# A change to a kernel

A Trainium2 kernel in Tile for eight cores. Each change is traced through the code before it is run; then its result is given, and at the end why.

## The inputs

From the reference program:

~~~python
kernel_name = 'mk_flamingo_gated_d1_seqx_r8_9386bf'
~~~

The reference program's inputs, by name, type and shape, before any split over the cores:

~~~text
x: bfloat16 [64, 64, 256]
ctx_1024: bfloat16 [64, 64, 128]
g_xattn: bfloat16 [1]
g_ffn: bfloat16 [1]
L0_xattn_Wq: bfloat16 [256, 256]
L0_xattn_bq: bfloat16 [256]
L0_xattn_Wk: bfloat16 [128, 256]
L0_xattn_bk: bfloat16 [256]
L0_xattn_Wv: bfloat16 [128, 256]
L0_xattn_bv: bfloat16 [256]
L0_xattn_Wkv_dca: bfloat16 [128, 512]
L0_xattn_bkv_dca: bfloat16 [512]
L0_xattn_qn_w: bfloat16 [16]
L0_xattn_qn_b: bfloat16 [16]
L0_xattn_kn_w: bfloat16 [16]
L0_xattn_kn_b: bfloat16 [16]
L0_xattn_kn_dca_w: bfloat16 [16]
L0_xattn_kn_dca_b: bfloat16 [16]
L0_xattn_Wo: bfloat16 [256, 256]
L0_xattn_bo: bfloat16 [256]
L0_ffn_gate_weight: bfloat16 [8, 256]
L0_ffn_w_gate: bfloat16 [8, 176, 256]
L0_ffn_w_up: bfloat16 [8, 176, 256]
L0_ffn_w_down: bfloat16 [8, 256, 176]
L0_ffn_sw_gate: bfloat16 [352, 256]
L0_ffn_sw_up: bfloat16 [352, 256]
L0_ffn_sw_down: bfloat16 [256, 352]
~~~

## The kernel

This version passes the check below. Lines that stand in the diff are not repeated here, as marked.

~~~python
import numpy as np
import ml_dtypes
from concourse import mybir
BF = mybir.dt.bfloat16
F32 = mybir.dt.float32
I32 = mybir.dt.int32
ACT = mybir.ActivationFunctionType
OP = mybir.AluOpType
AX = mybir.AxisListType
CORES = ("core_a", "core_b", "hbm")
WSZ = 880 + 512
def input_shard_spec():
    return {
        "x": (CORES, None, None),
        "ctx_1024": (CORES, None, None),
        "L0_ffn_w_gate": (CORES, None, None),
        "L0_ffn_w_up": (CORES, None, None),
        "L0_ffn_w_down": (CORES, None, None),
        "L0_ffn_sw_gate": (CORES, None),
        "L0_ffn_sw_up": (CORES, None),
        "L0_ffn_sw_down": (None, CORES),
    }
def _bf(a):
    return np.ascontiguousarray(a.astype(np.float32)).astype(ml_dtypes.bfloat16)
def _consts():
    ident = np.eye(128)
    j = np.arange(128) % 64
    ind = np.zeros((128, 128))
    ind[0] = j < 48
    ind[1] = j >= 48
    ones = np.zeros((128, 128))
    ones[0] = 1.0
    mask = np.stack([j < 48, j >= 48], 1).astype(np.float32)
    p = np.arange(128)
    tab = np.zeros((128, 10))
    tab[:, 0], tab[:, 1] = 1.0, 0.25
    for par in range(2):
        on = ((p // 16) % 2 == par).astype(np.float32)
        for i, sc in enumerate([4.0, 1.0, 4.0, 1.0]):
            tab[:, 2 + 4 * par + i] = sc * on
    pack = np.concatenate([ind, ones, mask, tab], 1)
    neg = np.zeros((2, 16, 2, 16, 2, 64))
    keys = np.arange(64)
    for ih in range(2):
        for jj in range(16):
            for w in range(2):
                neg[ih, jj, w, jj, ih, (keys >= 48) == (w == 1)] = -1.0
    return _bf(ident), _bf(pack), _bf(neg.reshape(64, 2048))
def kernel(tc, ins, outs):
    nc = tc.nc
    out = outs[0]
    x, ctx = ins["x"], ins["ctx_1024"]
    W = {k[3:]: v for k, v in ins.items() if k.startswith("L0_")}
    c_id, c_pk, c_ng = _consts()
    d_id = nc.inline_tensor(c_id, name="kident")
    d_pk = nc.inline_tensor(c_pk, name="kpack")
    d_ng = nc.inline_tensor(c_ng, name="kneg")
    cw_dram = nc.dram_tensor("cw_scratch", [2, 2048], BF)
    with (
        tc.sbuf_pool(name="wp", bufs=1) as wp,
        tc.sbuf_pool(name="ap", bufs=1) as ap,
        tc.sbuf_pool(name="sp", bufs=2) as sp,
        tc.psum_pool(name="pm", bufs=1) as pm,
    ):
        def a2():
            return pm.tile([128, 2, 512], F32, name="a2", tag="a2", bufs=3)
        def tpt():
            return pm.tile([128, 1024], BF, name="tp", tag="tp", bufs=1)
        def tpf():
            return pm.tile([128, 512], F32, name="tpf", tag="tp", bufs=1)
        def act_():
            return pm.tile([128, 1024], BF, name="ac", tag="ac", bufs=1)
        def acf():
            return pm.tile([128, 512], F32, name="acf", tag="ac", bufs=1)
        x_sb = ap.tile([128, 4, 256], BF, name="x_sb")
        xr = x[:, :, :].rearrange("(t b) s d -> (b s) t d", b=2)
        c_sb = ap.tile([128, 4, 128], BF, name="c_sb")
        identt = wp.tile([128, 128], BF, name="ident")
        ident = identt[:]
        wkv = wp.tile([128, 2, 512], BF, name="wkv")
        wq = wp.tile([128, 2, 256], BF, name="wq")
        pk = wp.tile([128, 268], BF, name="pk")
        ind, ones, maskc = pk[:, 0:128], pk[:, 128:256], pk[:, 256:258]
        nc.sync.dma_start(out=x_sb[:, 0:2, :], in_=xr[:, 0:2, :])
        nc.scalar.dma_start(out=c_sb[:], in_=ctx[:, :, :].rearrange("(t b) s d -> (b s) t d", b=2))
        nc.gpsimd.dma_start(out=identt[:], in_=d_id[:, :])
        nc.sync.dma_start(out=wkv[:, 0, 0:256], in_=W["xattn_Wk"][:, :])
        nc.scalar.dma_start(out=wkv[:, 1, :], in_=W["xattn_Wkv_dca"][:, :])
        nc.sync.dma_start(out=wkv[:, 0, 256:512], in_=W["xattn_Wv"][:, :])
# ... lines 90 to 95 stand in the diff
        nc.vector.memset(eps_hd[:], 16e-6)
        ball = wp.tile([128, 16, 3, 16], BF, name="ball")
        nc.vector.memset(ball[:], 0.0)
        bo = wp.tile([128, 256], BF, name="bo")
        nc.vector.memset(bo[:], 0.0)
        ctxm = ap.tile([128, 2, 8, 64], BF, name="ctxm")
        nc.vector.memset(ctxm[:], 0.0)
        nc.gpsimd.dma_start(out=ball[0:1, 0:8, 1:3, :], in_=W["xattn_bk"][:].rearrange("(o h t d) -> o h t d", o=1, h=8, t=2))
        nc.gpsimd.dma_start(out=ball[0:1, 8:16, 1:3, :], in_=W["xattn_bv"][:].rearrange("(o h t d) -> o h t d", o=1, h=8, t=2))
        bd = W["xattn_bkv_dca"][:].rearrange("(o t h d) -> o t h d", o=1, t=2, h=16)
        nc.gpsimd.dma_start(out=ball[1:2, :, 1, :], in_=bd[:, 0, :, :])
        nc.gpsimd.dma_start(out=ball[0:1, :, 0, :], in_=W["xattn_bq"][:].rearrange("(o h d) -> o h d", o=1, h=16))
        nc.gpsimd.dma_start(out=pk[:], in_=d_pk[:, :])
        nc.gpsimd.dma_start(out=ball[1:2, :, 2, :], in_=bd[:, 1, :, :])
        raw = wp.tile([128, 6], BF, name="raw")
# ... lines 111 to 118 stand in the diff
            nc.sync.dma_start(out=wn1[:, m, :], in_=W["ffn_" + a][0, 0:128, :])
            nc.sync.dma_start(out=wn2[0:48, m, :], in_=W["ffn_" + a][0, 128:176, :])
            nc.sync.dma_start(out=wn2[48:92, m, :], in_=W["ffn_" + b][:, :])
        wdn = wp.tile([128, 2, 220], BF, name="wdn")
        nc.sync.dma_start(out=wdn[:, :, 0:176], in_=W["ffn_w_down"][0, :, :].rearrange("(k p) f -> p k f", p=128))
        nc.sync.dma_start(out=wdn[:, :, 176:220], in_=W["ffn_sw_down"][:, :].rearrange("(k p) f -> p k f", p=128))
        gw = wp.tile([8, 256], BF, name="gw")
        nc.sync.dma_start(out=gw[:], in_=W["ffn_gate_weight"][:, :])
        wo = wp.tile([128, 2, 256], BF, name="wo")
        for c in range(2):
            nc.sync.dma_start(out=wo[64 * c:64 * c + 64, :, :], in_=W["xattn_Wo"][128 * c:128 * c + 128, :].rearrange("(k p) n -> p k n", p=64))
        negsel = wp.tile([64, 2048], BF, name="negsel")
        nc.gpsimd.dma_start(out=negsel[:], in_=d_ng[:, :])
        gb = wp.tile([128, 2], BF, name="gb")
        nc.gpsimd.dma_start(out=gb[:, 0:1], in_=ins["g_xattn"][:].partition_broadcast(128))
        nc.gpsimd.dma_start(out=gb[:, 1:2], in_=ins["g_ffn"][:].partition_broadcast(128))
        nc.gpsimd.dma_start(out=bo[0:1, :], in_=W["xattn_bo"][:].rearrange("(o n) -> o n", o=1))
        maxT = ap.tile([64, 4, 64], BF, name="maxT")
        vaug = ap.tile([128, 8, 8, 34], BF, name="vaug")
        mkf = wp.tile([128, 2], F32, name="mkf")
        nc.gpsimd.tensor_copy(out=mkf[:], in_=maskc)
        for i in range(2):
            nc.gpsimd.tensor_copy(
# ... lines 142 to 307 stand in the diff
                for bb in range(2):
                    for i in range(4):
                        b, ih, im = 2 * t + bb, i // 2, i % 2
                        nc.tensor.matmul(
# ... lines 312 to 323 stand in the diff
            for c in range(2):
                for bb in range(2):
                    for par in range(2):
                        for i in range(4):
                            b, ih, im = 2 * t + bb, i // 2, i % 2
                            nc.tensor.matmul(
# ... lines 330 to 350 stand in the diff
                c, im, par = hh // 4, (hh // 2) % 2, hh % 2
                for bb in range(2):
                    for ih in range(2):
                        nc.tensor.matmul(
                            s[64 * bb:64 * bb + 64, ih, hh * 34:hh * 34 + 34],
# ... lines 356 to 361 stand in the diff
            cn = sp.tile([128, 2, 2, 8, 16], BF, name="cn", tag="cn")
            for w in range(2):
                nc.vector.tensor_tensor(
                    out=cn[:, w, :, :, :], in0=v[:, :, :, 16 * w:16 * w + 16],
# ... lines 366 to 372 stand in the diff
                for w in range(2):
                    nc.tensor.matmul(s[:, k * 128:(k + 1) * 128], lhsT=cn[:, w, k, :, :].rearrange("p a b -> p (a b)"), rhs=ident, start=(w == 0), stop=(w == 1))
            nc.scalar.copy(out=ctxT[:, :, t * 128:(t + 1) * 128], in_=s[:, 0:256].rearrange("p (k n) -> p k n", k=2))
            nc.tensor.matmul(s[:, 256:512], lhsT=ones, rhs=bo[:], start=True, stop=False)
            for k in range(2):
                nc.tensor.matmul(s[:, 256:512], lhsT=ctxT[:, k, t * 128:(t + 1) * 128], rhs=wo[:, k, :], start=False, stop=(k == 1))
            nc.vector.scalar_tensor_tensor(out=x1[:, t, :], in0=s[:, 256:512], scalar=tg[:, 0:1], in1=x_sb[:, t, :], op0=OP.mult, op1=OP.add)
        x2T = ap.tile([128, 2, 512], BF, name="x2T")
        xlT = ap.tile([128, 2, 512], BF, name="xlT")
        cwb = ap.tile([128, 2, 8, 256], BF, name="cwb")
        def rsqrt_newton(r, v, eps):
            vh = sp.tile([128, 2], F32, name="vh", tag="vh")
            ve = sp.tile([128, 2], F32, name="ve", tag="ve")
            t = sp.tile([128, 2], F32, name="nt_", tag="nt_")
            nc.vector.tensor_scalar(out=ve[:], in0=v, scalar1=eps, scalar2=None, op0=OP.add)
            nc.vector.tensor_scalar(out=vh[:], in0=ve[:], scalar1=-0.5, scalar2=None, op0=OP.mult)
            nc.vector.tensor_scalar(out=r.bitcast(I32), in0=ve[:].bitcast(I32), scalar1=1, scalar2=None, op0=OP.arith_shift_right)
            nc.vector.tensor_scalar(out=r.bitcast(I32), in0=r.bitcast(I32), scalar1=-1, scalar2=0x5F3759DF, op0=OP.mult, op1=OP.add)
            for _ in range(3):
                nc.vector.tensor_tensor(out=t[:], in0=r, in1=r, op=OP.mult)
                nc.vector.tensor_tensor(out=t[:], in0=t[:], in1=vh[:], op=OP.mult)
# ... lines 394 to 400 stand in the diff
                last_exp.append(nc.scalar.activation(out=rs[:], in_=rs[:], func=ACT.Exp, scale=-0.5))
            else:
                rsqrt_newton(rs[:], mv[:, :, 1], 1e-5)
            ps, pl = tpt(), act_()
            for i in range(2):
                t = 2 * h + i
                xh = sp.tile([128, 256], BF, name="xh", tag="xh")
                nc.vector.tensor_scalar(out=xh[:], in0=x1[:, t, :], scalar1=mv[:, i, 0:1], scalar2=rs[:, i:i + 1], op0=OP.subtract, op1=OP.mult)
                for k in range(2):
                    nc.tensor.transpose(ps[:, k * 256 + i * 128:k * 256 + (i + 1) * 128], xh[:, k * 128:(k + 1) * 128], ident)
                xf = sp.tile([128, 256], F32, name="xf", tag="xf")
                nc.gpsimd.tensor_scalar(out=xf[:], in0=x1[:, t, :], scalar1=mv[:, i, 0:1], scalar2=rs[:, i:i + 1], op0=OP.subtract, op1=OP.mult)
                xl = sp.tile([128, 256], BF, name="xl", tag="xl")
                nc.gpsimd.tensor_tensor(out=xl[:], in0=xf[:], in1=xh[:], op=OP.subtract)
                for k in range(2):
                    nc.tensor.transpose(pl[:, k * 256 + i * 128:k * 256 + (i + 1) * 128], xl[:, k * 128:(k + 1) * 128], ident)
            nc.vector.tensor_copy(out=x2T[:, :, h * 256:(h + 1) * 256], in_=ps[:, 0:512].rearrange("p (k n) -> p k n", k=2))
            nc.scalar.copy(out=xlT[:, :, h * 256:(h + 1) * 256], in_=pl[:, 0:512].rearrange("p (k n) -> p k n", k=2))
        def route(h):
            lg = tpf()
            for i in range(2):
                t = 2 * h + i
                n = 0
                for src in (x2T, xlT):
                    for k in range(2):
                        nc.tensor.matmul(lg[:, i * 8:i * 8 + 8], lhsT=src[:, k, t * 128:(t + 1) * 128], rhs=gwT[:, k, :], start=(n == 0), stop=(n == 3))
                        n += 1
            lgv = lg[:, 0:16].rearrange("p (t e) -> p t e", e=8)
            sh = [128, 2, 8]
            m8 = sp.tile(sh, F32, name="m8", tag="m8")
            for i in range(2):
                nc.vector.max(out=m8[:, i, :], in_=lgv[:, i, :])
            ls = sp.tile(sh, F32, name="ls", tag="ls")
            nc.vector.tensor_tensor(out=ls[:], in0=lgv, in1=m8[:, :, 0:1].broadcast_to(sh), op=OP.subtract)
            mk = sp.tile(sh, F32, name="mk", tag="mk")
            nc.vector.tensor_tensor(out=mk[:], in0=lgv, in1=m8[:, :, 1:2].broadcast_to(sh), op=OP.is_ge)
            th = sp.tile(sh, F32, name="th", tag="th")
            nc.scalar.activation(out=th[:], in_=ls[:], func=ACT.Tanh, scale=0.5)
            den = sp.tile(sh, F32, name="den", tag="den")
            nc.vector.tensor_scalar(out=den[:], in0=th[:], scalar1=-1.0, scalar2=1.0, op0=OP.mult, op1=OP.add)
            nc.vector.reciprocal(out=den[:], in_=den[:])
            ee = sp.tile(sh, F32, name="ee", tag="ee")
            nc.vector.scalar_tensor_tensor(out=ee[:], in0=th[:], scalar=1.0, in1=den[:], op0=OP.add, op1=OP.mult)
            zz = sp.tile([128, 2], F32, name="zz", tag="zz")
            nc.vector.tensor_reduce(out=zz[:], in_=ee[:], axis=AX.X, op=OP.add)
            em = sp.tile(sh, F32, name="em", tag="em")
            nc.vector.tensor_tensor(out=em[:], in0=ee[:], in1=mk[:], op=OP.mult)
            z2 = sp.tile([128, 2], F32, name="z2", tag="z2")
            nc.vector.tensor_reduce(out=z2[:], in_=em[:], axis=AX.X, op=OP.add)
            nc.vector.scalar_tensor_tensor(out=z2[:], in0=zz[:], scalar=1e-20, in1=z2[:], op0=OP.mult, op1=OP.add)
            nc.vector.reciprocal(out=z2[:], in_=z2[:])
            cw = sp.tile(sh, BF, name="cw", tag="cw")
            nc.vector.tensor_tensor(out=cw[:], in0=em[:], in1=z2[:].unsqueeze(2).broadcast_to(sh), op=OP.mult)
            cwp = tpt()
            for i in range(2):
                nc.tensor.transpose(cwp[0:8, i * 128:(i + 1) * 128], cw[:, i, :], ident)
            cwT = sp.tile([8, 256], BF, name="cwT", tag="cwT")
# ... lines 458 to 471 stand in the diff
        route(0)
        ln2(1)
        route(1)
        hT = ap.tile([128, 2, 8, 2, 256], BF, name="hT")
        accs = []
        def gate_up(h, n, ps):
            e0, second = 2 * (n // 2), n % 2
            f, off = (92, 128) if second else (128, 0)
            for m in range(2):
                for j in range(2):
                    for k in range(2):
                        o = (2 * m + k) * 220 + off
                        nc.tensor.matmul(ps[0:f, m, j * 256:(j + 1) * 256], lhsT=every_w[:, e0 + j, o:o + f], rhs=x2T[:, k, h * 256:(h + 1) * 256], start=(k == 0), stop=(k == 1))
            sg = sp.tile([128, 512], BF, name="sg", tag="sg")
            nc.scalar.activation(out=sg[0:f, :], in_=ps[0:f, 0, :], func=ACT.Silu)
            nc.vector.tensor_tensor(out=hT[0:f, h, n, :, :].rearrange("p j n -> p (j n)"), in0=sg[0:f, :], in1=ps[0:f, 1, :], op=OP.mult)
        def down(h, n):
            e0, second = 2 * (n // 2), n % 2
            f, r, off = (92, 48, 1136) if second else (128, 128, 880)
            nc.vector.tensor_tensor(out=hT[0:r, h, n, :, :], in0=hT[0:r, h, n, :, :], in1=cwb[0:r, h, e0:e0 + 2, :], op=OP.mult)
            for j in range(2):
                for i in range(2):
                    nc.tensor.matmul(
                        accs[h][:, i * 256:(i + 1) * 256], lhsT=hT[0:f, h, n, j, i * 128:(i + 1) * 128],
                        rhs=every_w[0:f, e0 + j, off:off + 256], start=(n == 0 and j == 0 and i == 0),
                        stop=(n == 7 and j == 1 and i == 1), skip_group_check=True,
                    )
        mine = ap.tile([128, 4, 256], BF, name="mine")
        every = [ap.tile([128, 8, 512], BF, name=f"every{h}") for h in range(2)]
        ov = out[:, :, :].rearrange("b s d -> (b s) d").rearrange("(r h i p) d -> h p r i d", p=128, i=2, h=2)
        seq = [(h, n) for h in range(2) for n in range(8)]
        plan = {4: 1, 5: 1, 6: 1, 7: 1, 8: 2, 9: 2, 10: 2, 11: 1, 12: 1, 13: 1, 14: 1, 15: 2}
        done = 0
        with tc.collective(replica_groups=[list(range(8))], shared_outs=[e[:] for e in every], sems=2) as cc:
            recvs = cc.sems
            def finish(h):
                for i in range(2):
                    t = 2 * h + i
                    nc.vector.scalar_tensor_tensor(out=mine[:, t, :], in0=accs[h][:, i * 256:(i + 1) * 256], scalar=tg[:, 1:2], in1=x1[:, t, :], op0=OP.mult, op1=OP.add)
                cc.remote_dma_broadcast_einops(every[h][:], mine[:, 2 * h:2 * h + 2, :].rearrange("p t n -> p (t n)"), remote_sem=recvs[h], repeat="R p f -> S p R f")
                cc.wait_inc(recvs[h], 16, acquire=[every[h][:]])
                for i in range(2):
                    (nc.sync if i else nc.scalar).dma_start(out=ov[h][:, :, i, :], in_=every[h][:, :, i * 256:(i + 1) * 256])
            for s, (h, n) in enumerate(seq):
                gate_up(h, n, a2())
                for _ in range(plan.get(s, 0)):
                    dh, dn = seq[done]
                    if dn == 0:
                        accs.append(acf() if dh == 0 else tpf())
                    down(dh, dn)
                    done += 1
                    if dn == 7:
                        finish(dh)
            assert done == 15 or done == 16, done
            while done < 16:
                down(*seq[done])
                done += 1
                if done == 16:
                    finish(1)
~~~

## The check

Each version is built for the chip and then run in the instruction-level simulator with its race detector on. The run must end, and the outputs must be finite and agree with the reference within bounds. A version can fail by a data race, a semaphore race, a deadlock, NaN or inf, wrong values, a read of memory that it has not written, or a refusal by the build. The simulator fills memory that was never written with NaN and refuses most reads of bytes that still belong to an earlier tile. Tile gives a tile its slot at its first write; tiles of one tag take their slots in the order in which the code first writes them, while other ready work may be reordered; a deadlock over slots is found when the kernel is built.

## Change 1, to the kernel above

~~~diff
--- before.py
+++ after.py
@@ -90,6 +90,8 @@
         nc.scalar.dma_start(out=wq[:], in_=W["xattn_Wq"][:, :].rearrange("(k p) n -> p k n", p=128))
         nc.scalar.preload_act_table_set("natural_log_exp_and_others")
         nc.sync.dma_start(out=x_sb[:, 2:4, :], in_=xr[:, 2:4, :])
+        warm = wp.tile([128, 512], BF, name="warm")
+        nc.vector.memset(warm[:], 0.0)
         eps_ln = wp.tile([128, 1], F32, name="eps_ln")
         nc.vector.memset(eps_ln[:], 1e-5)
         eps_hd = wp.tile([128, 1], F32, name="eps_hd")
@@ -111,8 +113,6 @@
         for i, n in enumerate(["qn_w", "qn_b", "kn_w", "kn_b", "kn_dca_w", "kn_dca_b"]):
             (nc.sync if i < 3 else nc.gpsimd).dma_start(out=raw[:, i:i + 1], in_=W["xattn_" + n][:].partition_broadcast(8))
         lnc = wp.tile([128, 10], F32, name="lnc")
-        nc.vector.tensor_tensor(out=lnc[:, 0:6], in0=raw[:], in1=pk[:, 258:264], op=OP.mult)
-        nc.vector.tensor_tensor(out=lnc[:, 6:10], in0=raw[:, 2:6], in1=pk[:, 264:268], op=OP.mult)
         wn1 = wp.tile([128, 2, 256], BF, name="wn1")
         wn2 = wp.tile([92, 2, 256], BF, name="wn2")
         for m, (a, b) in enumerate([("w_gate", "sw_gate"), ("w_up", "sw_up")]):
@@ -142,166 +142,180 @@
                 out=vaug[:, :, :, 32 + i].rearrange("p b h -> p (b h)").unsqueeze(2),
                 in_=maskc[:, i:i + 1].unsqueeze(1).broadcast_to([128, 64, 1]),
             )
+        xnT = ap.tile([128, 2, 512], BF, name="xnT")
+        kblk = ap.tile([128, 2, 2, 4, 2, 64], BF, name="kblk")
+        qT = ap.tile([128, 2, 512], BF, name="qT")
+        wkc = wp.tile([128, 2, 256], BF, name="wkc")
+        wqc = wp.tile([128, 2, 256], BF, name="wqc")
+        bcs = wp.tile([128, 16, 2], F32, name="bcs")
+        bc = wp.tile([128, 16, 2, 16], BF, name="bc")
+        tg = wp.tile([128, 2], F32, name="tg")
+        mine_w = ap.tile([128, WSZ], BF, name="mine_w")
+        every_w = ap.tile([128, 8, WSZ], BF, name="every_w")
+        gwT = wp.tile([128, 2, 8], BF, name="gwT")
+        hs = {}
         def center(dst, src, n):
-            s = sp.tile([128, 32], F32, name="cs", tag="cs")
-            nc.vector.tensor_reduce(out=s[:, 0:n], in_=src, axis=AX.X, op=OP.add)
+            c = sp.tile([128, 32], F32, name="cs", tag="cs")
+            nc.vector.tensor_reduce(out=c[:, 0:n], in_=src, axis=AX.X, op=OP.add)
             nc.vector.scalar_tensor_tensor(
-                out=dst, in0=s[:, 0:n].unsqueeze(2).broadcast_to([128, n, 16]), scalar=-1.0 / 16,
+                out=dst, in0=c[:, 0:n].unsqueeze(2).broadcast_to([128, n, 16]), scalar=-1.0 / 16,
                 in1=src, op0=OP.mult, op1=OP.add,
             )
-        def ln_stats(src, h, mv):
-            for i in range(2):
-                st = sp.tile([128, 6], F32, name="st", tag="st")
-                nc.vector.bn_stats(out=st[:], in_=src[:, 2 * h + i, :])
-                nc.vector.bn_aggr(out=mv[:, i, :], in_=st[:])
-        xnT = ap.tile([128, 2, 512], BF, name="xnT")
-        def ln1(h):
+        def ln_stats1(src, t, mv):
+            st = sp.tile([128, 6], F32, name="st", tag="st")
+            nc.vector.bn_stats(out=st[:], in_=src[:, t, :])
+            nc.vector.bn_aggr(out=mv[:, t % 2, :], in_=st[:])
+        def warm_up():
+            w = pm.tile([128, 2, 512], F32, name="wps", tag="a2", bufs=3)
+            for i in range(8):
+                nc.tensor.matmul(w[:, 0, :], lhsT=warm[:, 0:128], rhs=warm[:], start=True, stop=True)
+            hs["slotA"] = w
+        def xs(h):
             mv = sp.tile([128, 2, 2], F32, name="mv", tag="mv")
-            ln_stats(x_sb, h, mv)
+            for i in range(2):
+                ln_stats1(x_sb, 2 * h + i, mv)
+            hs["mv", h] = mv
+        def xr(h):
             rs = sp.tile([128, 2], F32, name="rs", tag="rs")
-            nc.scalar.activation(out=rs[:], in_=mv[:, :, 1], func=ACT.Ln, bias=eps_ln[:])
+            nc.scalar.activation(out=rs[:], in_=hs["mv", h][:, :, 1], func=ACT.Ln, bias=eps_ln[:])
             nc.scalar.activation(out=rs[:], in_=rs[:], func=ACT.Exp, scale=-0.5)
-            ps = act_()
-            for i in range(2):
-                xn = sp.tile([128, 256], BF, name="xn", tag="xn")
-                nc.vector.tensor_scalar(out=xn[:], in0=x_sb[:, 2 * h + i, :], scalar1=mv[:, i, 0:1], scalar2=rs[:, i:i + 1], op0=OP.subtract, op1=OP.mult)
+            hs["rs", h] = rs
+        def xn(h):
+            mv, rs = hs["mv", h], hs["rs", h]
+            hs["xnp", h] = ps = act_()
+            for i in range(2):
+                t = sp.tile([128, 256], BF, name="xn", tag="xn")
+                (nc.gpsimd if h else nc.vector).tensor_scalar(out=t[:], in0=x_sb[:, 2 * h + i, :], scalar1=mv[:, i, 0:1], scalar2=rs[:, i:i + 1], op0=OP.subtract, op1=OP.mult)
                 for k in range(2):
-                    nc.tensor.transpose(ps[:, k * 256 + i * 128:k * 256 + (i + 1) * 128], xn[:, k * 128:(k + 1) * 128], ident)
-            nc.scalar.copy(out=xnT[:, :, h * 256:(h + 1) * 256], in_=ps[:, 0:512].rearrange("p (k n) -> p k n", k=2))
-        warm = wp.tile([128, 512], BF, name="warm")
-        nc.vector.memset(warm[:], 0.0)
-        wps = a2()
-        for i in range(9):
-            nc.tensor.matmul(wps[:, 0, :], lhsT=warm[:, 0:128], rhs=warm[:], start=True, stop=True)
-        ln1(0)
-        cps = tpt()
-        for t in range(4):
-            nc.tensor.transpose(cps[:, t * 128:(t + 1) * 128], c_sb[:, t, :], ident)
-        cv = cps[:, 0:512].rearrange("p (b s) -> p b s", s=64)
-        nc.scalar.copy(out=ctxm[:, 0, :, 0:48], in_=cv[:, :, 0:48])
-        nc.scalar.copy(out=ctxm[:, 1, :, 48:64], in_=cv[:, :, 48:64])
-        wkc = wp.tile([128, 2, 256], BF, name="wkc")
-        center(wkc[:, 0, :].rearrange("p (h d) -> p h d", d=16), wkv[:, 0, :].rearrange("p (h t d) -> p h t d", t=2, d=16)[:, :, 0, :], 16)
-        center(wkc[:, 1, :].rearrange("p (h d) -> p h d", d=16), wkv[:, 1, 0:256].rearrange("p (h d) -> p h d", d=16), 16)
-        bcs = wp.tile([128, 16, 2], F32, name="bcs")
-        bc = wp.tile([128, 16, 2, 16], BF, name="bc")
-        nc.vector.tensor_reduce(out=bcs[:], in_=ball[:, :, 0:2, :], axis=AX.X, op=OP.add)
-        nc.vector.scalar_tensor_tensor(
-            out=bc[:].rearrange("p h t d -> p (h t) d"), in0=bcs[:].rearrange("p h t -> p (h t)").unsqueeze(2).broadcast_to([128, 32, 16]),
-            scalar=-1.0 / 16, in1=ball[:, :, 0:2, :], op0=OP.mult, op1=OP.add,
-        )
-        wqc = wp.tile([128, 2, 256], BF, name="wqc")
-        center(wqc[:].rearrange("p k (h d) -> p (k h) d", d=16), wq[:].rearrange("p k (h d) -> p (k h) d", d=16), 32)
-        def head_norm(ps, tag):
-            sq = sp.tile([128, 512], BF, name="sq", tag="sq")
-            nc.scalar.activation(out=sq[:], in_=ps, func=ACT.Square)
-            ss = sp.tile([128, 32], F32, name="ss", tag="ss")
-            nc.vector.tensor_reduce(out=ss[:], in_=sq[:].rearrange("p (h d) -> p h d", d=16), axis=AX.X, op=OP.add)
-            rr = sp.tile([128, 32], F32, name="rr", tag="rr")
-            nc.scalar.activation(out=rr[:], in_=ss[:], func=ACT.Ln, bias=eps_hd[:])
-            nc.scalar.activation(out=rr[:], in_=rr[:], func=ACT.Exp, scale=-0.5)
-            nt = sp.tile([128, 512], BF, name="nt", tag=tag)
-            nc.vector.tensor_tensor(
-                out=nt[:].rearrange("p (h d) -> p h d", d=16), in0=ps.rearrange("p (h d) -> p h d", d=16),
-                in1=rr[:].unsqueeze(2).broadcast_to([128, 32, 16]), op=OP.mult,
+                    nc.tensor.transpose(ps[:, k * 256 + i * 128:k * 256 + (i + 1) * 128], t[:, k * 128:(k + 1) * 128], ident)
+        def xe(h):
+            nc.scalar.copy(out=xnT[:, :, h * 256:(h + 1) * 256], in_=hs["xnp", h][:, 0:512].rearrange("p (k n) -> p k n", k=2))
+        def ct():
+            hs["cps"] = cps = tpt()
+            for t in range(4):
+                nc.tensor.transpose(cps[:, t * 128:(t + 1) * 128], c_sb[:, t, :], ident)
+        def ce():
+            cv = hs["cps"][:, 0:512].rearrange("p (b s) -> p b s", s=64)
+            nc.scalar.copy(out=ctxm[:, 0, :, 0:48], in_=cv[:, :, 0:48])
+            nc.scalar.copy(out=ctxm[:, 1, :, 48:64], in_=cv[:, :, 48:64])
+        def ck():
+            center(wkc[:, 0, :].rearrange("p (h d) -> p h d", d=16), wkv[:, 0, :].rearrange("p (h t d) -> p h t d", t=2, d=16)[:, :, 0, :], 16)
+            center(wkc[:, 1, :].rearrange("p (h d) -> p h d", d=16), wkv[:, 1, 0:256].rearrange("p (h d) -> p h d", d=16), 16)
+        def cq():
+            center(wqc[:].rearrange("p k (h d) -> p (k h) d", d=16), wq[:].rearrange("p k (h d) -> p (k h) d", d=16), 32)
+        def cb():
+            nc.vector.tensor_reduce(out=bcs[:], in_=ball[:, :, 0:2, :], axis=AX.X, op=OP.add)
+            nc.vector.scalar_tensor_tensor(
+                out=bc[:].rearrange("p h t d -> p (h t) d"), in0=bcs[:].rearrange("p h t -> p (h t)").unsqueeze(2).broadcast_to([128, 32, 16]),
+                scalar=-1.0 / 16, in1=ball[:, :, 0:2, :], op0=OP.mult, op1=OP.add,
             )
-            return nt
-        kblk = ap.tile([128, 2, 2, 4, 2, 64], BF, name="kblk")
-        qT = ap.tile([128, 2, 512], BF, name="qT")
-        def k_part(h, ps, tp):
+        def lnc_cols():
+            nc.vector.tensor_tensor(out=lnc[:, 0:6], in0=raw[:], in1=pk[:, 258:264], op=OP.mult)
+            nc.vector.tensor_tensor(out=lnc[:, 6:10], in0=raw[:, 2:6], in1=pk[:, 264:268], op=OP.mult)
+        def kp(h):
+            ps = hs["k", h] = hs["slotA"][:, 0, :] if h == 0 else tpf()[:]
             for i in range(2):
                 o = ps[:, i * 256:(i + 1) * 256]
                 b0 = 4 * h + 2 * i
                 for w in range(2):
                     nc.tensor.matmul(o, lhsT=ctxm[:, w, b0:b0 + 2, :].rearrange("p b s -> p (b s)"), rhs=wkc[:, w, :], start=(w == 0), stop=False)
                 nc.tensor.matmul(o, lhsT=ind, rhs=bc[:, :, 1, :], start=False, stop=True)
-            nt = head_norm(ps, "ntk")
-            for i in range(2):
-                for c in range(2):
-                    nc.tensor.transpose(tp[:, c * 256 + i * 128:c * 256 + (i + 1) * 128], nt[:, i * 256 + c * 128:i * 256 + (c + 1) * 128], ident)
-            v = tp[:, 0:512].rearrange("p (c b s) -> p (c b) s", c=2, b=4)
-            for par in range(2):
-                o = kblk[:, h, :, :, par, :].rearrange("p c b s -> p (c b) s")
-                for w, (s0, s1) in enumerate([(0, 48), (48, 64)]):
-                    j = 2 + 4 * par + 2 * w
-                    if par:
-                        nc.scalar.activation(out=o[:, :, s0:s1], in_=v[:, :, s0:s1], func=ACT.Identity, scale=lnc[:, j:j + 1], bias=lnc[:, j + 1:j + 2])
-                    else:
-                        nc.vector.tensor_scalar(out=o[:, :, s0:s1], in0=v[:, :, s0:s1], scalar1=lnc[:, j:j + 1], scalar2=lnc[:, j + 1:j + 2], op0=OP.mult, op1=OP.add)
-        def q_part(h, ps, tp):
+        def qp(h):
+            ps = hs["q", h] = hs["slotA"][:, 1, :] if h == 0 else acf()[:]
             for i in range(2):
                 t = 2 * h + i
                 o = ps[:, i * 256:(i + 1) * 256]
                 for k in range(2):
                     nc.tensor.matmul(o, lhsT=xnT[:, k, t * 128:(t + 1) * 128], rhs=wqc[:, k, :], start=(k == 0), stop=False)
                 nc.tensor.matmul(o, lhsT=ones, rhs=bc[:, :, 0, :], start=False, stop=True)
-            nt = head_norm(ps, "ntq")
+        def sq(w, h):
+            hs["sq", w, h] = t = sp.tile([128, 512], BF, name="sq", tag="sq" + w)
+            nc.scalar.activation(out=t[:], in_=hs[w, h], func=ACT.Square)
+        def red(w, h):
+            hs["ss", w, h] = t = sp.tile([128, 32], F32, name="ss", tag="ss" + w)
+            nc.vector.tensor_reduce(out=t[:], in_=hs["sq", w, h][:].rearrange("p (h d) -> p h d", d=16), axis=AX.X, op=OP.add)
+        def rt(w, h):
+            hs["rr", w, h] = t = sp.tile([128, 32], F32, name="rr", tag="rr" + w)
+            nc.scalar.activation(out=t[:], in_=hs["ss", w, h][:], func=ACT.Ln, bias=eps_hd[:])
+            nc.scalar.activation(out=t[:], in_=t[:], func=ACT.Exp, scale=-0.5)
+        def mu(w, h):
+            hs["nt", w, h] = t = sp.tile([128, 512], BF, name="nt", tag="nt" + w)
+            nc.vector.tensor_tensor(
+                out=t[:].rearrange("p (h d) -> p h d", d=16), in0=hs[w, h].rearrange("p (h d) -> p h d", d=16),
+                in1=hs["rr", w, h][:].unsqueeze(2).broadcast_to([128, 32, 16]), op=OP.mult,
+            )
+        def tr(w, h):
+            hs["T", w, h] = tp = tpt() if w == "k" else act_()
+            nt = hs["nt", w, h]
             for i in range(2):
                 for c in range(2):
                     nc.tensor.transpose(tp[:, c * 256 + i * 128:c * 256 + (i + 1) * 128], nt[:, i * 256 + c * 128:i * 256 + (c + 1) * 128], ident)
+        def ke(h):
+            v = hs["T", "k", h][:, 0:512].rearrange("p (c b s) -> p (c b) s", c=2, b=4)
+            for par in range(2):
+                o = kblk[:, h, :, :, par, :].rearrange("p c b s -> p (c b) s")
+                for w, (s0, s1) in enumerate([(0, 48), (48, 64)]):
+                    j = 2 + 4 * par + 2 * w
+                    if par or h:
+                        nc.scalar.activation(out=o[:, :, s0:s1], in_=v[:, :, s0:s1], func=ACT.Identity, scale=lnc[:, j:j + 1], bias=lnc[:, j + 1:j + 2])
+                    else:
+                        nc.vector.tensor_scalar(out=o[:, :, s0:s1], in0=v[:, :, s0:s1], scalar1=lnc[:, j:j + 1], scalar2=lnc[:, j + 1:j + 2], op0=OP.mult, op1=OP.add)
+        def qe(h):
             nc.scalar.activation(
-                out=qT[:, :, h * 256:(h + 1) * 256], in_=tp[:, 0:512].rearrange("p (c n) -> p c n", c=2),
+                out=qT[:, :, h * 256:(h + 1) * 256], in_=hs["T", "q", h][:, 0:512].rearrange("p (c n) -> p c n", c=2),
                 func=ACT.Identity, scale=lnc[:, 0:1], bias=lnc[:, 1:2],
             )
-        def v_part(g, ps):
+        def vp(g):
+            hs["v", g] = ps = acf()
             for bl in range(4):
                 b = 4 * g + bl
-                for par in range(2):
-                    o = ps[64 * par:64 * par + 64, bl * 128:(bl + 1) * 128]
-                    vm = wkv[:, 0, :].rearrange("p (c r m t d) -> p c r m t d", c=2, r=2, t=2, d=16)[:, :, par, :, 1, :]
-                    vd = wkv[:, 1, 256:512].rearrange("p (c r m) -> p c r m", c=2, r=2)[:, :, par, :]
-                    vbi = ball[:].rearrange("p (c r m) t d -> p c r m t d", c=2, r=2)[:, :, par, :, 2, :]
+                for ih in range(2):
+                    o = ps[64 * ih:64 * ih + 64, bl * 128:(bl + 1) * 128]
+                    vm = wkv[:, 0, :].rearrange("p (c r m t d) -> p c r m t d", c=2, r=2, t=2, d=16)[:, :, ih, :, 1, :]
+                    vd = wkv[:, 1, 256:512].rearrange("p (c r m) -> p c r m", c=2, r=2)[:, :, ih, :]
+                    vbi = ball[:].rearrange("p (c r m) t d -> p c r m t d", c=2, r=2)[:, :, ih, :, 2, :]
                     nc.tensor.matmul(o, lhsT=ctxm[:, 0, b, :], rhs=vm, start=True, stop=False)
                     nc.tensor.matmul(o, lhsT=ctxm[:, 1, b, :], rhs=vd, start=False, stop=False)
                     nc.tensor.matmul(o, lhsT=ind[:, 0:64], rhs=vbi, start=False, stop=True)
+        def ve(g):
             for w in range(2):
                 nc.scalar.activation(
                     out=vaug[:, 4 * g:4 * g + 4, :, 16 * w:16 * w + 16].rearrange("p b h d -> p (b h) d"),
-                    in_=ps.rearrange("p (h d) -> p h d", d=16), func=ACT.Copy, scale=mkf[:, w:w + 1],
+                    in_=hs["v", g][:].rearrange("p (h d) -> p h d", d=16), func=ACT.Copy, scale=mkf[:, w:w + 1],
                 )
-        fa = a2()
-        k_part(0, fa[:, 0, :], tpt())
-        q_part(0, fa[:, 1, :], act_())
-        sa = a2()
-        v_part(0, sa[:, 0, :])
-        v_part(1, sa[:, 1, :])
-        ln1(1)
-        sb = a2()
-        k_part(1, sb[:, 0, :], tpt())
-        q_part(1, sb[:, 1, :], act_())
-        mine_w = ap.tile([128, WSZ], BF, name="mine_w")
-        every_w = ap.tile([128, 8, WSZ], BF, name="every_w")
-        tp = tpt()
-        for m in range(2):
+        def wt():
+            nc.gpsimd.memset(mine_w[64:128, 1136:1392], 0.0)
+            tp = act_()
+            for m in range(2):
+                for k in range(2):
+                    o = (2 * m + k) * 220
+                    nc.tensor.transpose(tp[:, o:o + 128], wn1[:, m, k * 128:(k + 1) * 128], ident)
+                    nc.tensor.transpose(tp[:, o + 128:o + 220], wn2[:, m, k * 128:(k + 1) * 128], ident[0:92, 0:92])
+            nc.scalar.copy(out=mine_w[:, 0:880], in_=tp[:, 0:880])
+            tp = tpt()
             for k in range(2):
-                o = (2 * m + k) * 220
-                nc.tensor.transpose(tp[:, o:o + 128], wn1[:, m, k * 128:(k + 1) * 128], ident)
-                nc.tensor.transpose(tp[:, o + 128:o + 220], wn2[:, m, k * 128:(k + 1) * 128], ident[0:92, 0:92])
-        nc.scalar.copy(out=mine_w[:, 0:880], in_=tp[:, 0:880])
-        tp = act_()
-        for k in range(2):
-            nc.tensor.transpose(tp[:, k * 128:(k + 1) * 128], wdn[:, k, 0:128], ident)
-            nc.tensor.transpose(tp[0:92, 256 + k * 128:256 + (k + 1) * 128], wdn[:, k, 128:220], ident)
-        for k in range(2):
-            nc.tensor.transpose(tp[:, 512 + k * 8:512 + k * 8 + 8], gw[:, k * 128:(k + 1) * 128], ident[0:8, 0:8])
-        nc.vector.memset(mine_w[64:128, 1136:1392], 0.0)
-        nc.vector.tensor_copy(out=mine_w[:, 880:1136], in_=tp[:, 0:256])
-        nc.vector.tensor_copy(out=mine_w[0:92, 1136:1392], in_=tp[0:92, 256:512])
-        gwT = wp.tile([128, 2, 8], BF, name="gwT")
-        nc.vector.tensor_copy(out=gwT[:], in_=tp[:, 512:528].rearrange("p (k e) -> p k e", k=2))
-        with tc.collective(replica_groups=[list(range(8))], shared_outs=[every_w[:]], sems=1) as cc:
-            (recv,) = cc.sems
-            cc.remote_dma_broadcast_einops(every_w[:], mine_w[:], remote_sem=recv, repeat="R p f -> S p R f")
-            cc.wait_inc(recv, 16, acquire=[every_w[:]])
-        tg = wp.tile([128, 2], F32, name="tg")
-        nc.scalar.activation(out=tg[:], in_=gb[:], func=ACT.Exp, scale=2.0)
-        nc.vector.tensor_scalar(out=tg[:], in0=tg[:], scalar1=1.0, scalar2=None, op0=OP.add)
-        nc.vector.reciprocal(out=tg[:], in_=tg[:])
-        nc.vector.tensor_scalar(out=tg[:], in0=tg[:], scalar1=-2.0, scalar2=1.0, op0=OP.mult, op1=OP.add)
+                nc.tensor.transpose(tp[:, k * 128:(k + 1) * 128], wdn[:, k, 0:128], ident)
+                nc.tensor.transpose(tp[0:92, 256 + k * 128:256 + (k + 1) * 128], wdn[:, k, 128:220], ident)
+            for k in range(2):
+                nc.tensor.transpose(tp[:, 512 + k * 8:512 + k * 8 + 8], gw[:, k * 128:(k + 1) * 128], ident[0:8, 0:8])
+            nc.scalar.copy(out=mine_w[:, 880:1136], in_=tp[:, 0:256])
+            nc.scalar.copy(out=mine_w[0:92, 1136:1392], in_=tp[0:92, 256:512])
+            nc.scalar.copy(out=gwT[:], in_=tp[:, 512:528].rearrange("p (k e) -> p k e", k=2))
+            with tc.collective(replica_groups=[list(range(8))], shared_outs=[every_w[:]], sems=1) as cc:
+                (recv,) = cc.sems
+                cc.remote_dma_broadcast_einops(every_w[:], mine_w[:], remote_sem=recv, repeat="R p f -> S p R f")
+                cc.wait_inc(recv, 16, acquire=[every_w[:]])
+        def tgu():
+            nc.scalar.activation(out=tg[:], in_=gb[:], func=ACT.Exp, scale=2.0)
+            nc.vector.tensor_scalar(out=tg[:], in0=tg[:], scalar1=1.0, scalar2=None, op0=OP.add)
+            nc.vector.reciprocal(out=tg[:], in_=tg[:])
+            nc.vector.tensor_scalar(out=tg[:], in0=tg[:], scalar1=-2.0, scalar2=1.0, op0=OP.mult, op1=OP.add)
         ctxT = ap.tile([128, 2, 512], BF, name="ctxT")
         last_exp = []
         x1 = ap.tile([128, 4, 256], F32, name="x1")
-        def scores(t, st):
+        sts = [dict() for _ in range(4)]
+        def S(t):
+            st = sts[t]
             h = t // 2
             s = a2()
             for c in range(2):
@@ -312,12 +326,17 @@
                             s[64 * ih:64 * ih + 64, im, c * 256 + bb * 128:c * 256 + bb * 128 + 128], lhsT=qT[32 * i:32 * i + 32, c, b * 64:(b + 1) * 64],
                             rhs=kblk[32 * i:32 * i + 32, h, c, b % 4, :, :].rearrange("p i s -> p (i s)"), start=True, stop=True,
                         )
+            st["s"] = st["sn"] = s
+        def M(t):
+            st = sts[t]
+            s = st["s"]
             mx = sp.tile([128, 16, 2], BF, name="mx", tag="mx")
             s3 = s[:].rearrange("p c (h s) -> p (c h) s", s=64)
             nc.vector.tensor_reduce(out=mx[:, :, 0], in_=s3[:, :, 0:48], axis=AX.X, op=OP.max)
             nc.vector.tensor_reduce(out=mx[:, :, 1], in_=s3[:, :, 48:64], axis=AX.X, op=OP.max)
             st["mx"] = mx
-        def probs(t, st):
+        def P(t):
+            st = sts[t]
             h = t // 2
             s = a2()
             sv = s[:].rearrange("p m (c r b q) -> p m c r b q", c=2, r=2, b=2)
@@ -330,21 +349,31 @@
                                 sv[64 * ih:64 * ih + 64, im, c, par, bb, :], lhsT=kblk[32 * i:32 * i + 32, h, c, b % 4, par, :],
                                 rhs=qT[32 * i:32 * i + 32, c, b * 64:(b + 1) * 64], start=(c + bb + par == 0), stop=False, skip_group_check=True,
                             )
-            tp = tpt()
+            st["sT"] = s
+        def MT(t):
+            st = sts[t]
+            tp = st["sn"][0:32, 0, 0:64].bitcast(BF)
             nc.tensor.transpose(tp[0:32, 0:128], st["mx"][:].rearrange("p h w -> p (h w)"), ident)
             for ih in range(2):
                 nc.vector.tensor_copy(out=maxT[32 * ih:32 * ih + 32, t, :], in_=tp[0:32, 64 * ih:64 * ih + 64])
+            s = st["sT"]
+            sv = s[:].rearrange("p m (c r b q) -> p m c r b q", c=2, r=2, b=2)
             for j in range(16):
                 im, c, bb, par = j // 8, (j // 4) % 2, (j // 2) % 2, j % 2
                 nc.tensor.matmul(
                     sv[:, im, c, par, bb, :], lhsT=negsel[:, j * 128:(j + 1) * 128],
                     rhs=maxT[:, t, :], start=False, stop=(j % 8 == 7), skip_group_check=True,
                 )
+            st["sT"] = s
+        def E(t):
+            st = sts[t]
+            s = st["sT"]
             pT = sp.tile([128, 2, 2, 2, 2, 64], BF, name="pT", tag="pT")
             for m in range(2):
                 last_exp.append(nc.scalar.activation(out=pT[:, m, :, :, :, :].rearrange("p c r b q -> p (c r b q)"), in_=s[:, m, :], func=ACT.Exp))
             st["p"] = pT
-        def pv(t, st):
+        def V(t):
+            st = sts[t]
             pT = st["p"]
             s = a2()
             for hh in range(8):
@@ -356,6 +385,10 @@
                             lhsT=pT[64 * ih:64 * ih + 64, im, c, par, bb, :],
                             rhs=vaug[64 * ih:64 * ih + 64, 2 * t + bb, hh, :], start=True, stop=True,
                         )
+            st["v"] = s
+        def N(t):
+            st = sts[t]
+            s = st["v"]
             v = s[:, :, 0:272].rearrange("p r (h n) -> p r h n", n=34)
             rc = sp.tile([128, 2, 8, 2], F32, name="rc", tag="rc")
             nc.vector.reciprocal(out=rc[:], in_=v[:, :, :, 32:34])
@@ -366,7 +399,8 @@
                     in1=rc[:, :, :, w:w + 1].broadcast_to([128, 2, 8, 16]), op=OP.mult,
                 )
             st["cn"] = cn
-        def oproj(t, st):
+        def O(t):
+            st = sts[t]
             cn = st["cn"]
             s = acf()
             for k in range(2):
@@ -394,7 +428,8 @@
                 nc.vector.scalar_tensor_tensor(out=r, in0=t[:], scalar=1.5, in1=r, op0=OP.add, op1=OP.mult)
         def ln2(h):
             mv = sp.tile([128, 2, 2], F32, name="mv2", tag="mv2")
-            ln_stats(x1, h, mv)
+            for i in range(2):
+                ln_stats1(x1, 2 * h + i, mv)
             rs = sp.tile([128, 2], F32, name="rs2", tag="rs2")
             if h == 0:
                 nc.scalar.activation(out=rs[:], in_=mv[:, :, 1], func=ACT.Ln, bias=eps_ln[:])
@@ -458,14 +493,15 @@
             nc.vector.tensor_copy(out=cwT[:], in_=cwp[0:8, 0:256])
             nc.sync.dma_start(out=cw_dram[h, :].rearrange("(e n) -> e n", e=8), in_=cwT[:])
             nc.sync.dma_start(out=cwb[:, h, :, :].rearrange("p e n -> p (e n)"), in_=cw_dram[h, :].partition_broadcast(128))
-        sts = [dict() for _ in range(4)]
-        S, P, V, O = scores, probs, pv, oproj
-        order = [(S, 0), (S, 1), (P, 0), (S, 2), (P, 1), (V, 0), (S, 3), (V, 1), (O, 0), (P, 2), (O, 1), (P, 3), (ln2, 0), (V, 2), (V, 3), (O, 2), (O, 3)]
-        for fn, t in order:
-            if fn is ln2:
-                ln2(t)
-            else:
-                fn(t, sts[t])
+        with tc.manual_schedule(engines={mybir.EngineType.PE, mybir.EngineType.Activation, mybir.EngineType.DVE}):
+            warm_up()
+            xs(0); xr(0); ct(); xn(0); ce(); ck(); xe(0); kp(0); cb(); cq(); sq("k", 0); qp(0)
+            red("k", 0); sq("q", 0); lnc_cols(); rt("k", 0); red("q", 0); mu("k", 0); rt("q", 0); tr("k", 0); ke(0)
+            mu("q", 0); tr("q", 0); xs(1); qe(0)
+            S(0); xr(1); S(1); kp(1); M(0); sq("k", 1); xn(1); P(0); xe(1); qp(1); red("k", 1); MT(0); sq("q", 1); rt("k", 1); M(1)
+            E(0); mu("k", 1); tr("k", 1); P(1); MT(1); red("q", 1); ke(1); rt("q", 1); E(1); vp(0); mu("q", 1); ve(0); tr("q", 1); V(0); qe(1)
+            N(0); S(2); tgu(); V(1); vp(1); N(1); ve(1); S(3); O(0); M(2); P(2); O(1); wt(); MT(2); M(3); E(2)
+            P(3); MT(3); E(3); ln2(0); V(2); N(2); V(3); N(3); O(2); O(3)
         pre = nc.scalar.preload_act_table_set("silu_and_others")
         for e in last_exp:
             tc.add_manual_dep(pre.ins, e.ins.name, mybir.DependencyInfo(mybir.DependencyClass.NoSync, mybir.DependencyReason.DATA), reason="table")
~~~

### Trace

1. The diff, hunk by hunk.
   - Hunk 1: `warm` (SBUF, pool wp) and its memset move up.
   - Hunk 2: the two `lnc` products leave the setup.
   - Hunk 3: the straight-line setup becomes small functions sharing a dict `hs`. The tiles `xnT`, `kblk`, `qT`, `wkc`, `wqc`, `bcs`, `bc`, `tg`, `mine_w`, `every_w`, `gwT` are declared first. PSUM tags a2 (3 slots of two banks), tp and ac (one bank each) are handed out differently. `xn(1)` and one memset go to gpsimd; some copies go to scalar.
   - Hunks 4 to 8: scores, probs, pv and oproj split into `S, M, P, MT, E, V, N, O`. The max transpose uses the score tile's own bank through `st["sn"]`.
   - Hunk 9: `ln2` calls `ln_stats1`.
   - Hunk 10: `order` becomes an explicit sequence under `tc.manual_schedule` for PE, Activation and DVE.

2. Names. `def xr(h)` rebinds `xr`, which held the input view. Does a DMA then index a function? Both uses, `xr[:, 0:2, :]` and `xr[:, 2:4, :]`, run before the `def`. `def sq` and `def xn` bind no name that their tiles use, since those are held in `t`. This closes.

3. Tag a2, three slots, in code order: `w` (slotA), S0, S1, P0, P1, V0, S2, V1, S3, P2, P3, V2, V3.
   - `w` is last read by `mu("q", 0)`, ahead of `S(0)`.
   - At `P(0)` the live tiles are S0 and S1, so slotA's slot serves.
   - At `P(1)`, S0 has ended with the maxT copies of `MT(0)`; S1 and P0 may be live, so one slot is free.
   - At `V(0)`, S1 ended in `MT(1)`, P0 in `E(0)` and P1 in `E(1)`.
   - At `P(2)`, S2 and S3 are live and V1 ended in `N(1)`; this is exactly three.
   - At `P(3)`, S2 and P2 have ended. V2 and V3 come after `E(3)`.
   No a2 tile needs a slot whose holder has a later access in the code.

4. Tag tp, one slot: cps (ends in `ce`), `tr("k",0)` (ends in `ke(0)`), `kp(1)` (ends in `mu("k",1)`), `tr("k",1)` (ends in `ke(1)`), the second tile of `wt`, then `ln2`. Each ends before the next begins.

5. One pair is out of order: `E(1); vp(0); mu("q", 1); ve(0)`. `vp(0)` on PE needs the slot that `mu("q",1)` on DVE still reads. Is that a cycle? `mu("q",1)` needs `rt("q",1)` on Activation, which needs `red("q",1)` and `sq("q",1)`, all earlier in the code and none dependent on `vp(0)`. DVE's earlier work needs only PE work up to `MT(1)`, also ahead of `vp(0)`. If the fixed order holds per engine, PE merely waits. A cycle would need one order across engines, which no printed line shows.

6. New names and moved reads, call by call: who writes each operand first?
   - `xs(0); xr(0); ct(); xn(0)`: x_sb, c_sb and ident come by DMA, eps_ln by memset; mv and rs are written in turn.
   - `ce()` writes ctxm; `ck()` writes wkc; `xe(0)` writes xnT columns 0:256.
   - `kp(0)` comes next. It reads ctxm (written), wkc (written), `ind` from pk (DMA), and `rhs=bc[:, :, 1, :]`.
   - Who writes `bc`? Its declaration is `bc = wp.tile([128, 16, 2, 16], BF, name="bc")`, with no memset. The only writer is in `cb()`: `out=bc[:].rearrange("p h t d -> p (h t) d")`.
   - The call line is `ck(); xe(0); kp(0); cb(); cq();`. `cb()` is called after `kp(0)`.

7. Testing that against the rest. Could another write reach `bc` first? The removed lines computed `bcs` and `bc` ahead of `k_part`; the diff moves them wholly into `cb`, and `bc` is declared only in this hunk, after the setup lines, so no earlier hidden line can name it. In `kp(0)`, i = 0: the w = 0 and w = 1 matmuls write `o = ps[:, 0:256]`, then `nc.tensor.matmul(o, lhsT=ind, rhs=bc[:, :, 1, :], start=False, stop=True)` reads 128 partitions by 256 bf16 values that nothing has written. i = 1 does the same for columns 256:512. `ind` is nonzero only in row 0 and row 1, but zero times NaN is NaN, so no row is masked.

8. Can scheduling repair it? Tile derives dependencies from accesses in code order: the read in `kp(0)` has no producer, and the write in `cb` becomes a write after that read. So the read is not put after the write. The tile also gets its slot at first write, which is later than this read. If the builder made the read wait for the slot, the write waiting for the read would close a cycle; the printed lines do not decide that. On their face this is a read of unwritten memory.

9. Remaining operands. `qp(0)` follows `cb` and `cq`, so bc and wqc exist for it. `lnc_cols()` precedes `ke(0)` and `qe(0)`. `S(0)` follows `qe(0)` and `ke(0)`; `S(2)` follows `qe(1)` and `ke(1)`. `V(0)` and `V(1)` use batches 0 to 3 after `ve(0)`; `V(2)` follows `ve(1)`. `tgu()` precedes `O(0)`, `wt()` precedes the routing. These close.

10. Operand legality. gpsimd's `xn(1)` reads x_sb, mv and rs and writes SBUF, and its memset of mine_w is in SBUF; the Trainium skill's PSUM page bars GpSimd only from PSUM. `MT` writes `s[0:32, 0, 0:64].bitcast(BF)`, 128 bf16 columns on 32 partitions in S's first bank, after M read it through `mx`. The PSUM page says that a 2-byte transpose writes aligned pairs in place when the run is even and starts on a word; 128 from offset 0 does. `MT` then writes maxT from it by VectorE. This closes.

11. sp tags with two slots: mx is M0, M1, then M2 after `MT(0)` and M3 after `MT(1)`; pT is E0, E1, then E2 after `V(0)` and E3 after `V(1)`; cn likewise ends in `O(0)` and `O(1)` before N2 and N3. No fault.

12. Weighing. The late slot release in step 5 is a stall, not a cycle, on a per-engine order. The read of `bc` in `kp(0)` ahead of its only writer `cb()` is certain on every schedule and comes first. The forecast is that this version fails with a read of memory never written; a slot deadlock at build is the less likely form of the same fault.

Verdict before the run: it reads memory that it has not written, or goes out of bounds (chance of passing: 4 in 100).

### Result

The version read memory that it had not written, or went out of bounds.

~~~text
concourse.bass_interp.WorkerFailure: Worker process crashed during simulation: 1 (exit code 1), 2 (exit code 1), 3 (exit code 1), 4 (exit code 1), 5 (exit code 1), 6 (exit code 1), 7 (exit code 1), 8 (exit code 1)
Worker 1 raised RuntimeError: Attempt to read data for sbuf tensor bc_181 (id: 36) accessed memory that's uninitialized
(The other workers' errors are in this exception's `raised`, and on stderr.)
~~~

## Trying a fix

Steps 6 to 8 found it: the message's sbuf tensor `bc_181` is `bc`, read by `kp(0)` before its sole writer `cb()`. A repair must issue the bias centering before that first matmul. Moving only `cb()` preserves the split and manual schedule; no other printed call has this slip.

~~~diff
--- before.py
+++ after.py
@@ -496,5 +496,5 @@
         with tc.manual_schedule(engines={mybir.EngineType.PE, mybir.EngineType.Activation, mybir.EngineType.DVE}):
             warm_up()
-            xs(0); xr(0); ct(); xn(0); ce(); ck(); xe(0); kp(0); cb(); cq(); sq("k", 0); qp(0)
+            xs(0); xr(0); ct(); xn(0); ce(); ck(); xe(0); cb(); kp(0); cq(); sq("k", 0); qp(0)
             red("k", 0); sq("q", 0); lnc_cols(); rt("k", 0); red("q", 0); mu("k", 0); rt("q", 0); tr("k", 0); ke(0)
             mu("q", 0); tr("q", 0); xs(1); qe(0)
~~~

With `cb()` first, `kp(0)` has a producer for `bc` and waits for it; `ball` is filled during setup. No tile or space is added. The remaining risk is the late release before `vp(0)`, whose slot `mu("q", 1)` still reads: nothing that `mu` needs depends on `vp(0)`, so per-engine order has no cycle. A hidden fault over slots or in the bitcast transpose target remains possible, but a pass is much likelier. Chance of passing: 85 in 100.

The patched version passed the check.

The run confirms that the order of `cb()` and `kp(0)` was the fault, and the check finds no second one behind it; the patched version was not run on a chip. The patch cures the fault. It keeps the split and the manual schedule, and DVE's order `ck`, `cb`, `cq` stays as it was. `kp(0)` now waits for both halves of `bc`, though it reads only `bc[:, :, 1, :]`. Calling `cb()` ahead of `ck()` would supply the write too.

## Why change 1 failed

The deciding rule is that a dependency that Tile derives from accesses in straight-line code can wait only for an access that stands earlier in the code, so there a read placed ahead of a tile's first write has no write of that tile to wait for. That such a read fails comes from the check's statement on unwritten memory, and the message reports it for `bc`. In the replaced code the reduction and the product into `bc` stood ahead of `k_part(0, ...)`, which protected the read.

A run on the chip, not made here, would go wrong too: by the code, the matmul would add whatever bytes the slot held in place of the centred bias. `ind` selects rows 0 and 1, so stale values there enter K directly.

The trace in hindsight. The forecast was right: step 6 decided it, and step 7 confirmed it with the sole writer. Step 1 miscounts the diff's hunks: there are nine, so `ln2` changes in hunk 8 and the explicit sequence is hunk 9, while the split of scores, probs, pv and oproj ends in hunk 7; nothing later rests on that count. The result settles the doubt left open in step 8: the build did not refuse with a slot cycle; the program ran and the read was reported. Step 8's remark on the slot wait and step 5's on a cross-engine order rested on builder behaviour that no printed line shows. Step 5's `vp(0)` ahead of `mu("q", 1)` stands in a call line that the patch does not change, and the patched version passes, so it was no deadlock there.

To carry over. When straight-line setup is cut into functions and re-sequenced by a call list, find for each read, a matmul's bias operand included, the call that writes the value it needs, and check that this call comes first. A memset in the setup does not remove the need: the early read would then raise no report and take the memset's value.
